# A change to a kernel

A Trainium2 kernel in raw Bass. Each change is traced through the code before it is run; then its result is given, and at the end why.

## The inputs

From the reference program:

~~~python
kernel_name = 'mk_prb_d1_jaxref_r4_b363d1'
_drawn_inputs = setup_inputs
def setup_inputs(seed: int=0):
    np.random.seed(seed)
    _w = jnp.asarray
    def _L0_attn_setup():
        import jax, jax.numpy as jnp
        import numpy as np
        BSZ, L, D, N = (2, 512, 256, 16)
        key = jax.random.key(seed)
        ks = jax.random.split(key, 6)
        x = jax.random.normal(ks[0], (BSZ, L, D), dtype=jnp.float32)
        A = -0.5 - 0.5 * jax.random.uniform(ks[1], (D, N), dtype=jnp.float32)
        s = 1.0 / np.sqrt(D)
        W_delta = jax.random.normal(ks[2], (D, D), dtype=jnp.float32) * s
        delta_bias = jnp.zeros((D,), dtype=jnp.float32)
        W_B = jax.random.normal(ks[3], (D * N, D), dtype=jnp.float32) * s
        W_C = jax.random.normal(ks[4], (D * N, D), dtype=jnp.float32) * s
        return {'x': x, 'A': A, 'W_delta': W_delta, 'delta_bias': delta_bias, 'W_B': W_B, 'W_C': W_C}
    _L0_attn_in = _L0_attn_setup()
    def _L0_ffn_setup():
        import jax, jax.numpy as jnp
        import numpy as np
        E = 8
        K = 2
        D = 256
        P = 1024
        key = jax.random.key(seed)
        ks = jax.random.split(key, 8)
        s = lambda fan_in: 1.0 / np.sqrt(fan_in)
        x = jax.random.normal(ks[0], (2, 512, D), dtype=jnp.float32)
        W1 = jax.random.normal(ks[1], (E, D, P), dtype=jnp.float32) * s(D)
        b1 = jax.random.normal(ks[2], (E, P), dtype=jnp.float32) * 0.01
        W2 = jax.random.normal(ks[3], (E, P, D), dtype=jnp.float32) * s(P)
        b2 = jax.random.normal(ks[4], (E, D), dtype=jnp.float32) * 0.01
        Wr = jax.random.normal(ks[5], (D, E), dtype=jnp.float32) * s(D)
        br = jax.random.normal(ks[6], (E,), dtype=jnp.float32) * 0.01
        return {'x': x, 'W1': W1, 'b1': b1, 'W2': W2, 'b2': b2, 'Wr': Wr, 'br': br}
    _L0_ffn_in = _L0_ffn_setup()
    _d = {'L0_attn_x': _L0_attn_in['x'], 'L0_attn_A': _L0_attn_in['A'], 'L0_attn_W_delta': _L0_attn_in['W_delta'], 'L0_attn_delta_bias': _L0_attn_in['delta_bias'], 'L0_attn_W_B': _L0_attn_in['W_B'], 'L0_attn_W_C': _L0_attn_in['W_C'], 'L0_ffn_W1': _L0_ffn_in['W1'], 'L0_ffn_b1': _L0_ffn_in['b1'], 'L0_ffn_W2': _L0_ffn_in['W2'], 'L0_ffn_b2': _L0_ffn_in['b2'], 'L0_ffn_Wr': _L0_ffn_in['Wr'], 'L0_ffn_br': _L0_ffn_in['br']}
    _x0 = _d['L0_attn_x']
    _d['L0_attn_x'] = jax.random.normal(jax.random.fold_in(jax.random.key(seed), 1), (2, 2048, 256), dtype=_x0.dtype)
    del _x0
    return _d
def setup_inputs(seed=0):
    import zlib
    import numpy as np
    out = dict(_drawn_inputs(seed))
    spreads = {'L0_attn_delta_bias': (0.0, 0.1)}
    factors = {'L0_ffn_b1': 38.052, 'L0_ffn_b2': 25.632, 'L0_ffn_br': 5.714}
    for name, (base, spread) in spreads.items():
        noise = np.random.default_rng([zlib.crc32(name.encode()), seed]).standard_normal(out[name].shape)
        drawn = base * np.exp(spread * noise) if base else spread * noise
        out[name] = jnp.asarray(drawn.astype(out[name].dtype))
    for name, factor in factors.items():
        out[name] = (out[name] * factor).astype(out[name].dtype)
    return out
~~~

## The kernel

This version passes the check below. Parts that the changes do not touch are left out, as marked.

~~~python
from contextlib import ExitStack
import concourse.bass as bass
import concourse.mybir as mybir
from concourse.alu_op_type import AluOpType as ALU
F32 = mybir.dt.float32
F16 = mybir.dt.float16
I32 = mybir.dt.int32
U32 = mybir.dt.uint32
ACT = mybir.ActivationFunctionType
AX = mybir.AxisListType
P = 128
B, L, D = 2, 2048, 256
T = B * L
N = 16
E = 8
F = 1024
KC = D // P
FC = F // P
NT = T // P
CH = 512
CT = CH // P
NCH = T // CH
RCH = L // CH
EPS = 1e-5
WSCALE = 64.0
BT = 256
BS = BT // P
NBLK = 2 * T // BT + E - 1
# ... lines 29 to 31 left out
TILES = KC * N
PIECE = 1024
NPIECE = 4
class Chain:
    def __init__(self, eng, sem):
        self.eng, self.sem, self.n = eng, sem, 0
    def run(self, ins):
        self.n += 1
        ins.then_inc(self.sem, 1)
        self.eng.wait_ge(self.sem, self.n)
def project_z(nc, keep, out, c, done):
    for hf in range(KC):
        k = 0
        for kc in range(KC):
            for a, b in ((0, 0), (0, 1), (1, 0)):
                k += 1
                ins = nc.tensor.matmul(out[hf][:], keep["Wd"][:, a, kc, hf * P:(hf + 1) * P],
                                       keep["xT"][:, bass.ds(c, 1), b, kc, :].squeeze(1),
                                       start=(k == 1), stop=(k == 3 * KC))
    ins.then_inc(done, 1)
def softplus_parts(nc, act, keep, src, z_ready, z_count, chain, chain_at, taken, ln_done):
    act.wait_ge(z_ready, z_count)
    for hf in range(KC):
        bias = keep["dbias"][:, hf:hf + 1]
        nc.scalar.activation(keep["zt"][:, hf], src[hf][:], ACT.Abs, scale=1.0 / WSCALE, bias=bias).then_inc(chain, 1)
        ins = nc.scalar.activation(keep["rel"][:, hf], src[hf][:], ACT.Relu, scale=1.0 / WSCALE, bias=bias)
        if taken is not None:
            ins.then_inc(taken, 1)
    act.wait_ge(chain, chain_at + KC)
    nc.scalar.activation(keep["zt"][:], keep["zt"][:], ACT.Exp, scale=-1.0).then_inc(chain, 1)
    act.wait_ge(chain, chain_at + (KC + 1))
    nc.scalar.activation(keep["zt"][:], keep["zt"][:], ACT.Ln, bias=1.0).then_inc(ln_done, 1)
def prologue(nc, io, keep, banks, ctx):
    def sb(name, shape, dt):
        return ctx.enter_context(nc.sbuf_tensor(name, shape, dt))
    def sem(name):
        return ctx.enter_context(nc.semaphore(name))
    GN = 2
    GW = GN * D
# ... lines 71 to 76 left out
    Wd = keep["Wd"]
# ... lines 78 to 93 left out
    rel, zt, dcur = keep["rel"], keep["zt"], keep["dcur"]
# ... lines 95 to 116 left out
    xt_done = [[sem(f"xt_done{par}{kc}") for kc in range(KC)] for par in range(2)]
# ... lines 118 to 123 left out
    z_chain = sem("z_chain")
# ... lines 125 to 128 left out
    WB = keep["WB"][:].rearrange("p h c n d -> p h c (n d)")
    WC = keep["WC"][:].rearrange("p h c n d -> p h c (n d)")
    xT = keep["xT"]
# ... lines 132 to 139 left out
    before = sb("before", [P, E], F32)
# ... lines 141 to 147 left out
    def xt_at(part, kc, i, par, lo=0, n=CH):
# ... lines 149 to 155 left out
    def _(sp):
# ... lines 157 to 164 left out
        with sp.Fori(0, NG // 2) as i:
            for par in range(2):
                at = i * (2 * GW) + par * GW
                sp.wait_ge(b_lo, i * 2 + (par + 1))
                sp.dma_start(stB[:, par], wb_v[:, :, bass.ds(at, GW)]).then_inc(b_in[par], 16)
                sp.wait_ge(c_lo, i * 2 + (par + 1))
                sp.dma_start(stC[:, par], wc_v[:, :, bass.ds(at, GW)]).then_inc(c_in[par], 16)
        sp.wait_ge(zero_set, 1)
        sp.dma_start(io["xs"].rearrange("(p r) d -> p r d", p=P),
                     zero[:].bitcast(F16).unsqueeze(1).broadcast_to([P, NSLOT // P, 2 * D])).then_inc(
                         keep["zeros_out"], 16)
    @block.gpsimd
    def _(pool):
# ... lines 178 to 202 left out
        def c_low(i):
            for par in range(2):
                pool.wait_ge(c_hi, i * 2 + (par + 1))
                at = i * (2 * GW) + par * GW
# ... lines 207 to 214 left out
        nc.gpsimd.tensor_tensor(dcur[:, 0], rel[:, 0], zt[:, 0], ALU.add).then_inc(delta_ready, 1)
        pool.wait_ge(delta_ready, 1)
    @block.scalar
    def _(act):
        act.wait_ge(small_in, 80)
        nc.scalar.activation(stWd[:], stWd[:], ACT.Copy, scale=WSCALE).then_inc(act_chain, 1)
        nc.scalar.activation(stWr[:], stWr[:], ACT.Copy, scale=WSCALE).then_inc(act_chain, 1)
        act.wait_ge(act_chain, 2)
        nc.scalar.activation(Wd[:, 0], stWd[:], ACT.Copy).then_inc(wd_hi, 1)
        nc.scalar.activation(Wr[:, 0], stWr[:], ACT.Copy).then_inc(wd_hi, 1)
        act.wait_ge(var_ready, 1)
        nc.scalar.activation(std[:], var[:], ACT.Sqrt).then_inc(std_ready, 1)
        def weight_group(i, par):
            at = i * (2 * GW) + par * GW
            act.wait_ge(b_in[par], i * 16 + 16)
            nc.scalar.activation(WB[:, 0, :, bass.ds(at, GW)], stB[:, par], ACT.Copy, scale=WSCALE).then_inc(b_hi, 1)
            act.wait_ge(c_in[par], i * 16 + 16)
            nc.scalar.activation(stC[:, par], stC[:, par], ACT.Copy, scale=WSCALE).then_inc(c_scaled, 1)
            act.wait_ge(c_scaled, i * 2 + (par + 1))
            nc.scalar.activation(WC[:, 0, :, bass.ds(at, GW)], stC[:, par], ACT.Copy).then_inc(c_hi, 1)
        def high_rows(i):
            for par in range(2):
                act.wait_ge(xn_ready, i * 2 + (par + 1))
                nc.scalar.activation(row_at(0, i, par), xcur[:, par], ACT.Copy).then_inc(row_hi, 1)
        def weights_and_copy(i, ahead):
# ... lines 240 to 244 left out
            nc.scalar.activation(xt_at(slice(0, 2), 0, i, 0), turned_parts(0, 0), ACT.Copy).then_inc(xt_done[0][0], 1)
# ... lines 246 to 254 left out
    def _(dve):
        v = nc.vector
        dve.sem_inc(b_lo, 2)
        for par, kc in ((0, 1), (1, 0), (1, 1)):
            dve.sem_inc(xt_done[par][kc], 1)
# ... lines 260 to 286 left out
        v.tensor_tensor(Wd[:, 1], stWd[:], Wd[:, 0], ALU.subtract).then_inc(wd_lo, 1)
        v.tensor_tensor(Wr[:, 1], stWr[:], Wr[:, 0], ALU.subtract).then_inc(wd_lo, 1)
        def normalise(i):
            for par in range(2):
                dve.wait_ge(row_lo, i * 2 + (par + 1))
                for q in range(CT):
                    t = i * (2 * CT) + (par * CT + q)
                    ins = v.tensor_scalar(xcur[:, par, q, :], xall[:, bass.ds(t, 1), :].rearrange("p a b -> p (a b)"),
                                          mean[:, bass.ds(t, 1)], rstd[:, bass.ds(t, 1)],
                                          ALU.subtract, ALU.mult)
                ins.then_inc(xn_ready, 1)
        def weights_and_copy(i, ahead):
            for par in range(2):
                at = i * (2 * GW) + par * GW
                dve.wait_ge(b_hi, i * 2 + (par + 1))
                v.scalar_tensor_tensor(WB[:, 1, :, bass.ds(at, GW)], stB[:, par], WSCALE, WB[:, 0, :, bass.ds(at, GW)],
                                       ALU.mult, ALU.subtract).then_inc(b_lo, 1)
            if ahead:
                normalise(i + 1)
            for par, kc in ((0, 1), (1, 0), (1, 1)):
                dve.wait_ge(xt_ready, i * (2 * KC) + (par * KC + kc + 1))
                v.tensor_scalar(xt_at(slice(0, 2), kc, i, par), turned_parts(par, kc), 1.0, None,
                                ALU.mult).then_inc(xt_done[par][kc], 1)
# ... lines 310 to 313 left out
        dve.wait_ge(sc_ready, NCH)
# ... lines 315 to 334 left out
        last = cs[:, :, NT - 1]
# ... lines 336 to 348 left out
        ch.run(v.tensor_tensor(off[:], off[:], before[:], ALU.subtract))
        ch.run(v.tensor_tensor(cs[:], cs[:], off[:].unsqueeze(2).broadcast_to([P, E, NT]), ALU.add))
        for k, oh in ((0, oh1), (1, oh2)):
            ch.run(v.tensor_tensor(tmp[:], oh[:], cs[:].rearrange("p e i -> p i e"), ALU.mult))
            ch.run(v.tensor_reduce(slotf[:, k, :], tmp[:], AX.X, ALU.add))
        ch.run(v.tensor_copy(keep["slot"][:], slotf[:]))
        ch.run(v.tensor_tensor(cmpe[:], endb[:].unsqueeze(1).broadcast_to([P, NBLK, E]),
                               blk[:].unsqueeze(2).broadcast_to([P, NBLK, E]), ALU.is_le))
        ch.run(v.tensor_reduce(ebf[:], cmpe[:], AX.X, ALU.add))
        ch.run(v.tensor_scalar(keep["eblk"][:], ebf[:], float(E - 1), None, ALU.min))
        dve.wait_ge(gap_exp, 1)
        ch.run(v.tensor_scalar(top[:], keep["w"][:, 1, :], 1.0, None, ALU.add))
        ch.run(v.reciprocal(keep["w"][:, 0, :], top[:]))
        ch.run(v.tensor_tensor(keep["w"][:, 1, :], keep["w"][:, 1, :], keep["w"][:, 0, :], ALU.mult))
    @block.tensor
    def _(pe):
        mm = nc.tensor.matmul
        pe.wait_ge(consts, 3)
        pe.wait_ge(wd_lo, 2)
        with pe.Fori(0, NCH // 2) as i:
            for par in range(2):
# ... lines 370 to 372 left out
                for kc in range(KC):
                    for b in range(2):
                        for q in range(CT):
                            t = bass.ds(i * (2 * CT) + (par * CT + q), 1)
                            ins = nc.tensor.transpose(turned_parts(par, kc)[:, b, q * P:(q + 1) * P],
                                                      rows[:, t, b, kc * P:(kc + 1) * P].squeeze(1), ident16[:])
                    ins.then_inc(xt_ready, 1)
            for par in range(2):
                for done in xt_done[par]:
                    pe.wait_ge(done, i + 2)
                for q in range(CT):
                    n = 0
                    for kc in range(KC):
                        for a, b in ((0, 0), (0, 1), (1, 0), (1, 1)):
                            n += 1
                            ins = mm(banks[6][:, bass.ds(i * (2 * CT * E) + (par * CT + q) * E, E)],
                                     xt_at(a, kc, i, par, q * P, P), Wr[:, b, kc, :],
                                     start=(n == 1), stop=(n == 4 * KC))
                ins.then_inc(sc_ready, 1)
        project_z(nc, keep, banks[4:6], 0, z_ready)
        pe.wait_ge(cnt_ready, 1)
        mm(banks[7][:, 0:E], tri[:], rowc[:], start=True, stop=True)
        mm(banks[7][:, E:2 * E], ones[:], rowc[:], start=True, stop=True).then_inc(cnt_sum, 1)
def expert_of(eng, keep, b):
    return eng.value_load(keep["eblk"][0:1, bass.ds(b, 1)], min_val=0, max_val=E - 1)
# ... lines 398 to 431 stand in the diff
    def sb(name, shape, dt):
# ... lines 433 to 443 stand in the diff
    state = sb("state", [P, TILES], F32)
# ... lines 445 to 457 stand in the diff
    w1 = xflat[:, 0:2048].bitcast(F16).rearrange("p (c h f) -> p c h f", c=KC, h=2)
    w2 = xflat[:, 2048:4096].bitcast(F16).rearrange("p (c h f d) -> p c h f d", c=2, h=2, f=FC // 2)
    h32 = xflat[:, 4096:6144].rearrange("p (f s) -> p f s", f=FC)
    hs = [xflat[:, 6144:8192].bitcast(F16).rearrange("p (a f s) -> p a f s", a=2, f=FC),
          xT[:, 0:2].rearrange("p r a c t -> p (r a c t)").rearrange("p (a f s) -> p a f s", a=2, f=FC)]
    gat = xT[:, 2:6].rearrange("p r a c t -> p (r a c t)").bitcast(F32).rearrange(
        "p (g q k d) -> p g q k d", g=2, q=CT, k=2)
    fb = [xT[:, 6].rearrange("p a c t -> p (a c t)").bitcast(F32).rearrange("p (q d) -> p q d", q=CT),
          stage[:, 3 * PIECE:4 * PIECE].rearrange("p (q d) -> p q d", q=CT)]
    a_ready = sem("a_ready")
    em1_done = sem("em1_done")
    ax_done = sem("ax_done")
    B_ready = sem("B_ready")
    C_ready = sem("C_ready")
    ux_done = sem("ux_done")
    h_done = sem("h_done")
    hc_done = sem("hc_done")
    c_taken = sem("c_taken")
    state_saved = sem("state_saved")
    x32_done = sem("x32_done")
    z_chain = sem("z_chain")
    ln_done = sem("ln_done")
    delta_done = sem("delta_done")
    piece_in = [sem("piece_in0"), sem("piece_in1")]
    piece_out = [sem("piece_out0"), sem("piece_out1")]
    p_scaled = sem("p_scaled")
# ... lines 484 to 491 stand in the diff
    y_out = [sem("y_out0"), sem("y_out1")]
    H_done = sem("H_done")
    gelu_done = sem("gelu_done")
    hi_done = sem("hi_done")
    lo_done = sem("lo_done")
    base_in = sem("base_in")
    base_out = sem("base_out")
    fb_in = [sem("fb_in0"), sem("fb_in1")]
    fb_out = [sem("fb_out0"), sem("fb_out1")]
# ... lines 501 to 507 stand in the diff
        return g // TILES, g % TILES // N, g % N
    def chunk_tokens(c):
        return slice(c * CT, (c + 1) * CT)
# ... lines 511 to 517 stand in the diff
    def _(sp):
        def load_piece(k):
            ex, pc, par = k // NPIECE, k % NPIECE, k % 2
            if k >= 2:
                sp.wait_ge(p_lo, k - 1)
            if pc < KC:
                sp.dma_start(wst[:, par, :], io["W1"][ex, pc * P:(pc + 1) * P, :]).then_inc(piece_in[par], 16)
            else:
                fc = (pc - KC) * (FC // 2)
                sp.dma_start(wst[:, par, :].rearrange("p (c d) -> p c d", d=D),
                             io["W2"][ex, fc * P:(fc + FC // 2) * P, :].rearrange("(c p) d -> p c d", p=P))\
# ... lines 529 to 533 left out
        def load_w1(b):
            ex = expert_of(sp, keep, b)
            if b >= 1:
                sp.wait_ge(H_done, b * PAIRS)
            if b >= 2:
                sp.wait_ge(gelu_done, (b - 1) * FC)
            sp.dma_start(w1, io["wsplit"][bass.ds(ex, 1), :, 0:KC].rearrange("a p c h f -> p (a c) h f"))\
                .then_inc(w1_in, 16)
            sp.dma_start(b1[:, b % 2], io["b1"][bass.ds(ex, 1)].rearrange("a p c -> p (a c)")).then_inc(w1_in, 16)
# ... lines 543 to 568 stand in the diff
            if i == 0:
                sp.wait_ge(C_ready, (NCH - 1) * TILES)
            if i >= 2:
                sp.wait_ge(fb_out[i % 2], i // 2 * 16)
            if i == NCH - 2:
                sp.wait_ge(base_out, (NCH - 1) * 16)
            sp.dma_start(fb[i % 2], io["mid"][:, chunk_tokens(i), :]).then_inc(fb_in[i % 2], 16)
        def store_rows(i):
            sp.wait_ge(row_added, (i + 1) * 2 * CT)
            sp.dma_start(io["out_tok"][:, chunk_tokens(i), :], fb[i % 2]).then_inc(fb_out[i % 2], 16)
        load_piece(0)
        load_piece(1)
        for g in range(TILE_N):
            c, s = divmod(g, TILES)
            if g >= 3 and g % 2 == 1 and (g - 3) // 2 < SPLITS:
                k = (g - 3) // 2
                store_piece(k)
                if k + 2 < SPLITS:
                    load_piece(k + 2)
            if g == 2 * SPLITS + 4:
                for par in range(2):
                    sp.wait_ge(piece_out[par], SPLITS // 2 * 16)
                sp.wait_ge(scattered, 2 * NT * 16)
                load_slots(0)
                load_slots(1)
                load_w1(0)
                load_w2(0)
            if s == 20:
# ... lines 597 to 615 stand in the diff
            part = finish_part(g - 5)
# ... lines 617 to 623 stand in the diff
        sp.wait_ge(fb_out[1], (NCH // 2 - 1) * 16)
        sp.wait_ge(base_out, NCH * 16)
    @block.scalar
    def _(act):
        def exp_tile(g):
            c, hf, n = tile(g)
            if n == 0:
                act.wait_ge(delta_done, c * KC + hf if c else hf)
            if g >= AR:
                act.wait_ge(h_done, g - AR + 1)
            nc.scalar.activation(aexp[:, g % AR], dcur[:, hf, :], ACT.Exp,
# ... lines 635 to 643 stand in the diff
            nc.scalar.activation(state[:, s:s + 1], hb[:, g % HR, CH - 1:CH], ACT.Copy).then_inc(state_saved, 1)
        def scale_piece(k):
            par = k % 2
            act.wait_ge(piece_in[par], (k // 2 + 1) * 16)
            nc.scalar.activation(wst[:, par, :], wst[:, par, :], ACT.Copy, scale=WSCALE).then_inc(p_scaled, 1)
        def high_piece(k):
            par = k % 2
            if k >= 2:
                act.wait_ge(piece_out[par], k // 2 * 16)
            act.wait_ge(p_scaled, k + 1)
            nc.scalar.activation(whl[:, par, 0, :], wst[:, par, :], ACT.Copy).then_inc(p_hi, 1)
# ... lines 655 to 689 stand in the diff
        for g in range(LEAD):
            exp_tile(g)
        for g in range(LEAD - 1):
# ... lines 693 to 704 stand in the diff
                else:
                    high_piece(g // 2)
            if g >= 1 and z_part(g - 1) is not None:
# ... lines 708 to 720 stand in the diff
            if c or hf:
                pool.wait_ge(ax_done, c * TILES + hf * N - N if c == 0 else (c - 1) * TILES + hf * N + N)
            nc.gpsimd.tensor_tensor(x32[:, hf], xT[:, c, 0, hf], xT[:, c, 1, hf], ALU.add).then_inc(x32_done, 1)
# ... lines 724 to 734 stand in the diff
                pool.wait_ge(ln_done, c)
            nc.gpsimd.tensor_tensor(dcur[:, hf], rel[:, hf], zt[:, hf], ALU.add).then_inc(delta_done, 1)
        def low_piece(k):
            par = k % 2
            pool.wait_ge(p_hi, k + 1)
            nc.gpsimd.tensor_tensor(whl[:, par, 1, :], wst[:, par, :], whl[:, par, 0, :],
                                    ALU.subtract).then_inc(p_lo, 1)
        def low_h(b, q):
            fs = slice(q * (FC // 2), (q + 1) * (FC // 2))
            pool.wait_ge(hi_done, b * 2 + q + 1)
            nc.gpsimd.tensor_tensor(hs[b % 2][:, 1, fs, :], h32[:, fs, :], hs[b % 2][:, 0, fs, :],
                                    ALU.subtract).then_inc(lo_done, 1)
        def gather(i, j):
            q, k = j // 2, j % 2
            if j == 0:
                if i == 0:
                    for par in range(2):
                        pool.wait_ge(y_out[par], (NBLK + 1 - par) // 2 * 16)
                if i >= 2:
                    pool.wait_ge(row_added, (i - 1) * 2 * CT)
            t = i * CT + q
# ... lines 756 to 760 left out
        for g in range(TILE_N):
            c, s = divmod(g, TILES)
            times_x(g)
            if s == 2:
                add_delta(c, 1)
            if s == 5:
                restore_x(c, 1)
            if s == 22 and c + 1 < NCH:
# ... lines 769 to 801 stand in the diff
            first = c % RCH == 0
            saved = (c // RCH * (RCH - 1) + c % RCH - 1) * TILES + s + 1
            if g >= HR:
                cp = (g - HR) // TILES
                if cp % RCH != RCH - 1:
# ... lines 807 to 821 stand in the diff
        def acc_op(g):
            c, hf, n = tile(g)
            if n == 0:
                return
# ... lines 826 to 848 stand in the diff
            if j == 0:
                dve.wait_ge(gathered[i % 2], (i // 2 + 1) * 2 * CT * 16)
                if i == NCH - 1:
                    dve.wait_ge(base_in, NCH * 16)
                else:
                    dve.wait_ge(fb_in[i % 2], (i // 2 + 1) * 16)
            t = i * CT + q
            if k == 1:
                dve.wait_ge(row_added, i * 2 * CT + j - CT + 1)
            v.scalar_tensor_tensor(rows[:, q], gat[:, i % 2, q, k], keep["w"][:, k, t:t + 1], rows[:, q],
                                   ALU.mult, ALU.add).then_inc(row_added, 1)
# ... lines 860 to 867 stand in the diff
                ux_op(g + 1)
            scan_op(g)
            if g >= 1:
                acc_op(g - 1)
# ... lines 872 to 883 stand in the diff
    @block.tensor
    def _(pe):
        mm = nc.tensor.matmul
        def project(bank, W, g, done):
            c, hf, n = tile(g)
            k = 0
            for kc in range(KC):
                for a, b in ((0, 0), (0, 1), (1, 0)):
                    k += 1
                    ins = mm(bank[:], W[:, a, kc, n, hf * P:(hf + 1) * P], xT[:, c, b, kc, :],
# ... lines 894 to 975 stand in the diff
                project_z(*z_part(g))
        for half in range(2):
            turn_rows(NCH - 1, half)
def program(nc, io):
    io["xs"] = nc.dram_tensor("xs", [NSLOT, 2 * D], F16).ap()
    io["ys"] = nc.dram_tensor("ys", [NSLOT, D], F32).ap()
    io["mid"] = nc.dram_tensor("mid", [P, NT, D], F32).ap()
    io["wsplit"] = nc.dram_tensor("wsplit", [E, P, NPIECE, 2, PIECE], F16).ap()
    io["x_tok"] = io["x"].rearrange("b (i p) d -> p (b i) d", p=P)
    io["out_tok"] = io["out"].rearrange("b (i p) d -> p (b i) d", p=P)
    with ExitStack() as ctx:
        keep = {}
        def kp(name, shape, dt):
            keep[name] = ctx.enter_context(nc.sbuf_tensor(f"k_{name}", shape, dt))
        kp("WB", [P, 2, KC, N, D], F16)
        kp("WC", [P, 2, KC, N, D], F16)
        kp("xT", [P, NCH, 2, KC, CH], F16)
        kp("Wd", [P, 2, KC, D], F16)
        kp("rel", [P, KC, CH], F32)
        kp("zt", [P, KC, CH], F32)
        kp("dcur", [P, KC, CH], F32)
# ... lines 997 to 1000 left out
        kp("ident16", [P, P], F16)
        kp("zero", [P, D], F32)
        kp("w", [P, 2, NT], F32)
        kp("slot", [P, 2, NT], U32)
        kp("eblk", [P, NBLK], I32)
        kp("x", [P, NT, D], F32)
        keep["rows"] = keep["x"][:].bitcast(F16).rearrange("p t (a d) -> p t a d", a=2)
        keep["zeros_out"] = ctx.enter_context(nc.semaphore("zeros_out"))
        banks = [ctx.enter_context(nc.psum_tensor(f"bank{i}", [P, 512], F32)) for i in range(8)]
        with ExitStack() as c1:
            prologue(nc, io, keep, banks, c1)
        with ExitStack() as c1:
            scan_and_experts(nc, io, keep, banks, c1)
def kernel(**inputs):
# ... lines 1015 to 1018 left out
    arrays = {
# ... lines 1020 to 1023 left out
        "WBT": a["L0_attn_W_B"].reshape(D, N, D).transpose(2, 1, 0).reshape(D, N * D),
# ... lines 1025 to 1040 left out
~~~

## The check

Each version is built for the chip and then run in the instruction-level simulator with its race detector on. The run must end, and the outputs must be finite and agree with the reference within bounds. A version can fail by a data race, a semaphore race, a deadlock, NaN or inf, wrong values, a read of memory that it has not written, or a refusal by the build. The simulator fills memory that was never written with NaN and refuses most reads of bytes that still belong to an earlier tile. The race detector takes semaphore waits and drains, with what follows from them, as order. Queue order serves between TensorE's matmuls and transposes, except in the row-tile case below; on another engine it does not order a compute instruction's write after an earlier compute instruction's read, whatever the distance. It also counts as data races, when nothing orders them, two engines on one PSUM bank and 32-partition quadrant, reads included; two matmuls from different row tiles of one tiling mode into one bank and quadrant; and two Pool instructions in which different Q7 cores both read or both write the same 16 partitions, the cores being counted from each operand's start partition. A wait on an engine's compute instruction covers its earlier compute instructions. Most reads of SBUF or PSUM bytes last written under another tensor's name are refused, padding included.

## Change 1, to the kernel above

~~~diff
--- before.py
+++ after.py
@@ -398,34 +398,46 @@
 TILE_N = NCH * TILES
 E0 = 74
 STEP = 4
-F0 = E0 + STEP * NBLK + 3
+E_END = E0 + STEP * NBLK
+F0 = E_END + 6
 SPLITS = E * NPIECE
 def block_at(g, shift):
     b, r = divmod(g - E0 - shift, STEP)
     return b if r == 0 and 0 <= b < NBLK else None
 def turn_block(g):
-    return 0 if g == E0 - 1 else block_at(g, 1 - STEP) if g > E0 else None
-def down_block(g):
-    return block_at(g, 2 + STEP)
+    return 0 if g == E0 - 2 else block_at(g, -STEP) if g >= E0 else None
+def down_part(g):
+    for s in range(BS):
+        b = block_at(g, STEP + 2 + s)
+        if b is not None:
+            return b, s
+    return None
 def z_part(g):
     c, s = divmod(g, TILES)
     return (c + 1, (s - 13) // 4) if s in (13, 17) and c + 1 < NCH else None
 def row_part(g):
     c, s = divmod(g, TILES)
     return (c - 1, (s - 5) // 4) if s in (5, 9) and c >= 1 else None
-def shared_bank_uses():
+def turn_bank_uses():
     order = []
     for g in range(TILE_N):
         if turn_block(g) is not None:
             order.append(("turn", turn_block(g)))
-        if down_block(g) is not None:
-            order.append(("down", down_block(g)))
         if row_part(g) is not None:
             order.append(("row",) + row_part(g))
         if z_part(g) is not None:
             order.append(("z",) + z_part(g))
     order += [("row", NCH - 1, 0), ("row", NCH - 1, 1)]
     return {name: i for i, name in enumerate(order)}
+def tile_banks(always, spare):
+    last, bank, before = {}, [], []
+    for g in range(TILE_N):
+        allowed = always + ([spare] if g < E0 - 2 or g >= E_END else [])
+        pick = min(allowed, key=lambda k: last.get(k, -1))
+        bank.append(pick)
+        before.append(last.get(pick))
+        last[pick] = g
+    return bank, before
 def expert_of(eng, keep, b):
     return eng.value_load(keep["eblk"][0:1, b:b + 1], min_val=0, max_val=E - 1)
 def scan_and_experts(nc, io, keep, banks, ctx):
@@ -433,11 +445,10 @@
         return ctx.enter_context(nc.sbuf_tensor(name, shape, dt))
     def sem(name):
         return ctx.enter_context(nc.semaphore(name))
-    AR, ER, XR, HR, BR, CR = 6, 2, 2, 3, 3, 2
+    AR, MR, HR = 6, 5, 3
     LEAD = AR - 1
     aexp = sb("aexp", [P, AR, CH], F32)
-    em1 = sb("em1", [P, ER, CH], F32)
-    ax = sb("ax", [P, XR, CH], F32)
+    ax = sb("ax", [P, MR, CH], F32)
     hb = sb("hb", [P, HR, CH], F32)
     x32 = sb("x32", [P, KC, CH], F32)
     ysum = sb("ysum", [P, 2, KC, CH], F32)
@@ -445,13 +456,16 @@
     base = sb("base", [P, CT, D], F32)
     stage = sb("stage", [P, 4 * PIECE], F32)
     b1 = sb("b1", [P, 2, FC], F32)
-    Bps, Cps, Hps, Sps = banks[0:3], banks[3:5], banks[5:7], banks[7]
+    xbt1 = sb("xbt1", [P, 2, KC, BT], F16)
+    Hps, Yps, Tps = banks[4:6], banks[6], banks[7]
+    b_bank, b_before = tile_banks([0, 1], 4)
+    c_bank, c_before = tile_banks([2, 3], 5)
     xT, WB, WC, A = keep["xT"], keep["WB"], keep["WC"], keep["A"]
     rel, zt, dcur, xrows = keep["rel"], keep["zt"], keep["dcur"], keep["x"]
     wst = stage[:, 0:2 * PIECE].rearrange("p (r f) -> p r f", r=2)
     whl = stage[:, 2 * PIECE:4 * PIECE].bitcast(F16).rearrange("p (r h f) -> p r h f", r=2, h=2)
     xb = stage[:, 0:PIECE].bitcast(F16).rearrange("p (r s d) -> p r s d", r=2, s=BS)
-    xbt = stage[:, PIECE:PIECE + 512].bitcast(F16).rearrange("p (a c s) -> p a c s", a=2, c=KC)
+    xbt = [stage[:, PIECE:PIECE + 512].bitcast(F16).rearrange("p (a c s) -> p a c s", a=2, c=KC), xbt1[:]]
     b2 = stage[:, PIECE + 512:2 * PIECE].rearrange("p (r d) -> p r d", r=2)
     yo = stage[:, 2 * PIECE:3 * PIECE].rearrange("p (r s d) -> p r s d", r=2, s=BS)
     xflat = xrows[:].rearrange("p t d -> p (t d)")
@@ -484,8 +498,10 @@
     p_hi = sem("p_hi")
     p_lo = sem("p_lo")
     scattered = sem("scattered")
-    shared_made = sem("shared_made")
-    shared_taken = sem("shared_taken")
+    turn_made = sem("turn_made")
+    turn_taken = sem("turn_taken")
+    y_made = sem("y_made")
+    y_taken = sem("y_taken")
     w1_in = sem("w1_in")
     w2_in = sem("w2_in")
     xb_in = [sem("xb_in0"), sem("xb_in1")]
@@ -501,7 +517,7 @@
     gathered = [sem("gathered0"), sem("gathered1")]
     row_added = sem("row_added")
     PAIRS = FC // 2
-    USE = shared_bank_uses()
+    USE = turn_bank_uses()
     ys_v = io["ys"].rearrange("(b s p) d -> p b s d", s=BS, p=P)
     xs_v = io["xs"].rearrange("(b s p) d -> p b s d", s=BS, p=P)
     def tile(g):
@@ -511,7 +527,7 @@
     def products(g):
         return g + 1 - (g // N + 1)
     def finish_part(g):
-        i, r = divmod(g - F0, 3)
+        i, r = divmod(g - F0, 2)
         return (i, r) if 0 <= i < NCH else None
     block = ctx.enter_context(nc.Block())
     @block.sync
@@ -543,26 +559,26 @@
         def load_w2(b):
             ex = expert_of(sp, keep, b)
             if b >= 1:
-                sp.wait_ge(shared_made, USE["down", b - 1] + 1)
+                sp.wait_ge(y_made, b)
             if b >= 2:
-                sp.wait_ge(shared_taken, USE["down", b - 2] + 1)
+                sp.wait_ge(y_taken, b - 1)
             sp.dma_start(w2.rearrange("p c h f d -> p c h (f d)"),
                          io["wsplit"][bass.ds(ex, 1), :, KC:NPIECE].rearrange("a p c h f -> p (a c) h f"))\
                 .then_inc(w2_in, 16)
             sp.dma_start(b2[:, b % 2], io["b2"][bass.ds(ex, 1), :].broadcast_to([P, D])).then_inc(w2_in, 16)
         def load_slots(b):
             if b >= 2:
-                sp.wait_ge(shared_made, USE["turn", b - 2] + 1)
+                sp.wait_ge(turn_made, USE["turn", b - 2] + 1)
             sp.dma_start(xb[:, b % 2], xs_v[:, b]).then_inc(xb_in[b % 2], 16)
         def store_block(b):
-            sp.wait_ge(shared_taken, USE["down", b] + 1)
+            sp.wait_ge(y_taken, b + 1)
             sp.dma_start(ys_v[:, b], yo[:, b % 2]).then_inc(y_out[b % 2], 16)
         def load_base(c):
             if c >= 1:
                 sp.wait_ge(base_out, c * 16)
             sp.dma_start(base[:], io["x_tok"][:, chunk_tokens(c), :]).then_inc(base_in, 16)
         def store_base(c):
-            sp.wait_ge(shared_taken, USE["row", c, 1] + 1)
+            sp.wait_ge(turn_taken, USE["row", c, 1] + 1)
             dst = io["mid"] if c < NCH - 1 else io["out_tok"]
             sp.dma_start(dst[:, chunk_tokens(c), :], base[:]).then_inc(base_out, 16)
         def load_rows(i):
@@ -597,19 +613,18 @@
                 load_base(c)
             if s == 10 and c >= 1:
                 store_base(c - 1)
-            b = block_at(g, 1)
+            b = block_at(g, 2)
             if b is not None and b + 1 < NBLK:
                 load_w1(b + 1)
-            b = block_at(g, 2)
             if b is not None and b + 3 < NBLK:
                 load_slots(b + 3)
-            if b == 0:
-                load_slots(2)
-            b = block_at(g, 3 + STEP)
+            b = block_at(g, STEP + 4)
             if b is not None:
-                store_block(b)
                 if b + 1 < NBLK:
                     load_w2(b + 1)
+                store_block(b)
+            if g == E0:
+                load_slots(2)
             part = finish_part(g)
             if part is not None and part[1] == 0 and part[0] < NCH - 1:
                 load_rows(part[0])
@@ -617,7 +632,7 @@
             if part is not None and part[1] == 0 and part[0] < NCH - 1:
                 store_rows(part[0])
         for i in range(NCH - 1):
-            if F0 + 3 * i + 5 >= TILE_N:
+            if F0 + 2 * i + 5 >= TILE_N:
                 store_rows(i)
         store_base(NCH - 1)
         sp.wait_ge(fb_out[0], NCH // 2 * 16)
@@ -635,9 +650,9 @@
                                  scale=A[:, hf, n:n + 1]).then_inc(a_ready, 1)
         def less_one(g):
             act.wait_ge(a_ready, g + 1)
-            if g >= ER:
-                act.wait_ge(ax_done, g - ER + 1)
-            nc.scalar.activation(em1[:, g % ER], aexp[:, g % AR], ACT.Copy, bias=-1.0).then_inc(em1_done, 1)
+            if g >= MR:
+                act.wait_ge(ux_done, g - MR + 1)
+            nc.scalar.activation(ax[:, g % MR], aexp[:, g % AR], ACT.Copy, bias=-1.0).then_inc(em1_done, 1)
         def save_state(g):
             act.wait_ge(h_done, g + 1)
             s = g % TILES
@@ -655,35 +670,35 @@
         def take_z(c, hf):
             if hf == 0:
                 act.wait_ge(delta_done, (c - 1) * KC + 1)
-            act.wait_ge(shared_made, USE["z", c, hf] + 1)
+            act.wait_ge(turn_made, USE["z", c, hf] + 1)
             bias = keep["dbias"][:, hf:hf + 1]
-            nc.scalar.activation(zt[:, hf], Sps[:], ACT.Abs, scale=1.0 / WSCALE, bias=bias).then_inc(z_chain, 1)
-            nc.scalar.activation(rel[:, hf], Sps[:], ACT.Relu, scale=1.0 / WSCALE, bias=bias).then_inc(shared_taken, 1)
+            nc.scalar.activation(zt[:, hf], Tps[:], ACT.Abs, scale=1.0 / WSCALE, bias=bias).then_inc(z_chain, 1)
+            nc.scalar.activation(rel[:, hf], Tps[:], ACT.Relu, scale=1.0 / WSCALE, bias=bias).then_inc(turn_taken, 1)
         def softplus(c):
             act.wait_ge(z_chain, (c - 1) * (KC + 1) + KC)
             nc.scalar.activation(zt[:], zt[:], ACT.Exp, scale=-1.0).then_inc(z_chain, 1)
             act.wait_ge(z_chain, c * (KC + 1))
             nc.scalar.activation(zt[:], zt[:], ACT.Ln, bias=1.0).then_inc(ln_done, 1)
         def take_x(b):
-            act.wait_ge(shared_made, USE["turn", b] + 1)
+            act.wait_ge(turn_made, USE["turn", b] + 1)
+            if b >= 2:
+                act.wait_ge(H_done, (b - 1) * PAIRS)
+            nc.scalar.activation(xbt[b % 2].rearrange("p a c s -> p (a c s)"), Tps[:].bitcast(F16),
+                                 ACT.Copy).then_inc(turn_taken, 1)
+        def gelus(b, q):
+            act.wait_ge(w1_in, (b + 1) * 32)
             if b >= 1:
-                act.wait_ge(H_done, b * PAIRS)
-            nc.scalar.activation(xbt.rearrange("p a c s -> p (a c s)"), Sps[:].bitcast(F16),
-                                 ACT.Copy).then_inc(shared_taken, 1)
-        def gelus(b):
-            act.wait_ge(w1_in, (b + 1) * 32)
-            for fc in range(FC):
+                act.wait_ge(lo_done, (b - 1) * 2 + q + 1)
+            for fc in range(q * (FC // 2), (q + 1) * (FC // 2)):
                 if fc % 2 == 0:
                     act.wait_ge(H_done, b * PAIRS + fc // 2 + 1)
-                if fc % (FC // 2) == 0 and b >= 1:
-                    act.wait_ge(lo_done, (b - 1) * 2 + fc // (FC // 2) + 1)
                 nc.scalar.activation(h32[:, fc, :], Hps[fc // 2 % 2][:, fc % 2 * BT:(fc % 2 + 1) * BT],
                                      ACT.Gelu_apprx_tanh, bias=b1[:, b % 2, fc:fc + 1],
                                      scale=1.0 / WSCALE).then_inc(gelu_done, 1)
         def high_h(b, q):
             act.wait_ge(gelu_done, b * FC + (q + 1) * (FC // 2))
             if b >= 2:
-                act.wait_ge(shared_made, USE["down", b - 2] + 1)
+                act.wait_ge(y_made, b - 1)
             fs = slice(q * (FC // 2), (q + 1) * (FC // 2))
             nc.scalar.activation(hs[b % 2][:, 0, fs, :], h32[:, fs, :], ACT.Copy).then_inc(hi_done, 1)
         act.wait_ge(keep["zeros_out"], 16)
@@ -693,12 +708,23 @@
             less_one(g)
         for g in range(TILE_N):
             c, s = divmod(g, TILES)
-            if g + LEAD < TILE_N:
+            first, second = block_at(g, 1), block_at(g, 2)
+            if first is not None:
+                gelus(first, 0)
+                high_h(first, 0)
+            if second is not None:
+                gelus(second, 1)
+                high_h(second, 1)
+                if g - 1 + LEAD < TILE_N:
+                    exp_tile(g - 1 + LEAD)
+            if g >= 1 and (g - 1) // TILES % RCH != RCH - 1:
+                save_state(g - 1)
+            if g >= 1 and turn_block(g - 1) is not None:
+                take_x(turn_block(g - 1))
+            if first is None and g + LEAD < TILE_N:
                 exp_tile(g + LEAD)
             if g + LEAD - 1 < TILE_N:
                 less_one(g + LEAD - 1)
-            if g >= 1 and (g - 1) // TILES % RCH != RCH - 1:
-                save_state(g - 1)
             if g < 2 * SPLITS:
                 if g % 2 == 0:
                     scale_piece(g // 2)
@@ -708,13 +734,6 @@
                 take_z(*z_part(g - 1))
                 if z_part(g - 1)[1] == KC - 1:
                     softplus(c + 1)
-            if g >= 1 and turn_block(g - 1) is not None:
-                take_x(turn_block(g - 1))
-            b = block_at(g, 0)
-            if b is not None:
-                gelus(b)
-                for q in range(2):
-                    high_h(b, q)
     @block.gpsimd
     def _(pool):
         def restore_x(c, hf):
@@ -724,11 +743,9 @@
         def times_x(g):
             c, hf, n = tile(g)
             pool.wait_ge(em1_done, g + 1)
-            if g >= XR:
-                pool.wait_ge(ux_done, g - XR + 1)
             if n == 0:
                 pool.wait_ge(x32_done, c * KC + hf + 1)
-            nc.gpsimd.tensor_tensor(ax[:, g % XR], em1[:, g % ER], x32[:, hf], ALU.mult).then_inc(ax_done, 1)
+            nc.gpsimd.tensor_tensor(ax[:, g % MR], ax[:, g % MR], x32[:, hf], ALU.mult).then_inc(ax_done, 1)
         def add_delta(c, hf):
             pool.wait_ge(a_ready, (c - 1) * TILES + hf * N + N if c else 1)
             if c:
@@ -769,33 +786,33 @@
                 add_delta(c + 1, 0)
             if s == 23 and c + 1 < NCH:
                 restore_x(c + 1, 0)
-            if g >= 3 and g % 2 == 1 and (g - 3) // 2 < SPLITS:
-                low_piece((g - 3) // 2)
+            if g >= 4 and g % 2 == 0 and (g - 4) // 2 < SPLITS:
+                low_piece((g - 4) // 2)
             if g < 2 * NT:
                 i, k = g // 2, g % 2
                 nc.gpsimd.indirect_dma_start(
                     out=io["xs"], out_offset=bass.IndirectOffsetOnAxis(keep["slot"][:, k, i:i + 1], 0),
                     in_=keep["rows"][:, i].rearrange("p a d -> p (a d)"), in_offset=None).then_inc(scattered, 16)
-            b = block_at(g, 3)
-            if b is not None:
-                for q in range(2):
+            for q in range(2):
+                b = block_at(g, 5 + q)
+                if b is not None:
                     low_h(b, q)
             part = finish_part(g)
             if part is not None:
-                for j in range(part[1] * 3, min(part[1] * 3 + 3, 2 * CT)):
+                for j in range(part[1] * CT, (part[1] + 1) * CT):
                     gather(part[0], j)
-        for g in range(TILE_N, F0 + 3 * NCH):
+        for g in range(TILE_N, F0 + 2 * NCH):
             part = finish_part(g)
-            for j in range(part[1] * 3, min(part[1] * 3 + 3, 2 * CT)):
+            for j in range(part[1] * CT, (part[1] + 1) * CT):
                 gather(part[0], j)
     @block.vector
     def _(dve):
         v = nc.vector
         def ux_op(g):
-            bank = Bps[g % BR][:]
+            bank = banks[b_bank[g]][:]
             dve.wait_ge(ax_done, g + 1)
             dve.wait_ge(B_ready, g + 1)
-            v.tensor_tensor(bank, ax[:, g % XR], bank, ALU.mult).then_inc(ux_done, 1)
+            v.tensor_tensor(bank, ax[:, g % MR], bank, ALU.mult).then_inc(ux_done, 1)
         def scan_op(g):
             c, s = divmod(g, TILES)
             dve.wait_ge(ux_done, g + 1)
@@ -807,15 +824,15 @@
                     dve.wait_ge(state_saved, (cp // RCH * (RCH - 1) + cp % RCH) * TILES + (g - HR) % TILES + 1)
             if not first:
                 dve.wait_ge(state_saved, saved)
-            v.tensor_tensor_scan(hb[:, g % HR], aexp[:, g % AR], Bps[g % BR][:],
+            v.tensor_tensor_scan(hb[:, g % HR], aexp[:, g % AR], banks[b_bank[g]][:],
                                  0.0 if first else state[:, s:s + 1], ALU.mult, ALU.add).then_inc(h_done, 1)
         def hc_op(g):
             c, hf, n = tile(g)
-            bank = Cps[g % CR][:]
+            bank = banks[c_bank[g]][:]
             dve.wait_ge(C_ready, g + 1)
             dve.wait_ge(h_done, g + 1)
             if n == 0 and c >= 2:
-                dve.wait_ge(shared_made, USE["row", c - 2, 1] + 1)
+                dve.wait_ge(turn_made, USE["row", c - 2, 1] + 1)
             dst, done = (ysum[:, c % 2, hf], c_taken) if n == 0 else (bank, hc_done)
             v.scalar_tensor_tensor(dst, hb[:, g % HR], keep["rA"][:, hf, n:n + 1], bank, ALU.mult,
                                    ALU.mult).then_inc(done, 1)
@@ -826,23 +843,23 @@
             dve.wait_ge(hc_done, products(g))
             dve.wait_ge(c_taken, g)
             dst = ysum[:, c % 2, hf]
-            v.tensor_tensor(dst, dst, Cps[g % CR][:], ALU.add).then_inc(c_taken, 1)
+            v.tensor_tensor(dst, dst, banks[c_bank[g]][:], ALU.add).then_inc(c_taken, 1)
         def take_y(b):
-            dve.wait_ge(shared_made, USE["down", b] + 1)
+            dve.wait_ge(y_made, b + 1)
             if b >= 2:
                 dve.wait_ge(y_out[b % 2], b // 2 * 16)
-            v.scalar_tensor_tensor(yo[:, b % 2], Sps[:].rearrange("p (s d) -> p s d", d=D), 1.0 / WSCALE,
+            v.scalar_tensor_tensor(yo[:, b % 2], Yps[:].rearrange("p (s d) -> p s d", d=D), 1.0 / WSCALE,
                                    b2[:, b % 2].unsqueeze(1).broadcast_to([P, BS, D]), ALU.mult,
-                                   ALU.add).then_inc(shared_taken, 1)
+                                   ALU.add).then_inc(y_taken, 1)
         def add_rows(c, half):
             if half == 0:
                 dve.wait_ge(base_in, (c + 1) * 16)
                 if c == NCH - 1:
                     dve.wait_ge(row_added, NCH * 2 * CT)
-            dve.wait_ge(shared_made, USE["row", c, half] + 1)
+            dve.wait_ge(turn_made, USE["row", c, half] + 1)
             dst = base[:, half * 2:half * 2 + 2].rearrange("p q d -> p (q d)")
-            v.scalar_tensor_tensor(dst, Sps[:], 1.0 / (WSCALE * WSCALE), dst, ALU.mult,
-                                   ALU.add).then_inc(shared_taken, 1)
+            v.scalar_tensor_tensor(dst, Tps[:], 1.0 / (WSCALE * WSCALE), dst, ALU.mult,
+                                   ALU.add).then_inc(turn_taken, 1)
         def add_expert(i, j):
             q, k = j % CT, j // CT
             rows = base if i == NCH - 1 else fb[i % 2]
@@ -860,8 +877,8 @@
         ux_op(0)
         for g in range(TILE_N):
             c, s = divmod(g, TILES)
-            if g >= 1 and down_block(g - 1) is not None:
-                take_y(down_block(g - 1))
+            if block_at(g, STEP + 4) is not None:
+                take_y(block_at(g, STEP + 4))
             if g >= 1 and row_part(g - 1) is not None:
                 add_rows(*row_part(g - 1))
             if g + 1 < TILE_N:
@@ -872,12 +889,12 @@
             hc_op(g)
             part = finish_part(g - 3)
             if part is not None:
-                for j in range(part[1] * 3, min(part[1] * 3 + 3, 2 * CT)):
+                for j in range(part[1] * CT, (part[1] + 1) * CT):
                     add_expert(part[0], j)
         acc_op(TILE_N - 1)
-        for g in range(TILE_N, F0 + 3 * NCH + 3):
+        for g in range(TILE_N, F0 + 2 * NCH + 3):
             part = finish_part(g - 3)
-            for j in range(part[1] * 3, min(part[1] * 3 + 3, 2 * CT)):
+            for j in range(part[1] * CT, (part[1] + 1) * CT):
                 add_expert(part[0], j)
         for half in range(2):
             add_rows(NCH - 1, half)
@@ -894,82 +911,93 @@
                              start=(k == 1), stop=(k == 3 * KC))
             ins.then_inc(done, 1)
         def project_b(g):
-            if g >= BR:
-                pe.wait_ge(h_done, g - BR + 1)
-            project(Bps[g % BR], WB, g, B_ready)
+            if b_before[g] is not None:
+                pe.wait_ge(h_done, b_before[g] + 1)
+            if g >= E_END and b_bank[g] == 4:
+                pe.wait_ge(gelu_done, NBLK * FC)
+            project(banks[b_bank[g]], WB, g, B_ready)
         def project_c(g):
-            if g >= CR:
-                pe.wait_ge(c_taken, g - CR + 1)
-            project(Cps[g % CR], WC, g, C_ready)
-        def shared_free(use):
+            if c_before[g] is not None:
+                pe.wait_ge(c_taken, c_before[g] + 1)
+            if g >= E_END and c_bank[g] == 5:
+                pe.wait_ge(gelu_done, NBLK * FC)
+            project(banks[c_bank[g]], WC, g, C_ready)
+        def turn_free(use):
             if USE[use] >= 1:
-                pe.wait_ge(shared_taken, USE[use])
+                pe.wait_ge(turn_taken, USE[use])
         def turn(b):
             pe.wait_ge(xb_in[b % 2], (b // 2 + 1) * 16)
-            shared_free(("turn", b))
+            turn_free(("turn", b))
             for a in range(2):
                 for kc in range(KC):
                     for s in range(BS):
                         at = (a * KC + kc) * BS + s
-                        ins = nc.tensor.transpose(Sps[:].bitcast(F16)[:, at * P:(at + 1) * P],
+                        ins = nc.tensor.transpose(Tps[:].bitcast(F16)[:, at * P:(at + 1) * P],
                                                   xb[:, b % 2, s, (a * KC + kc) * P:(a * KC + kc + 1) * P],
                                                   keep["ident16"][:])
-            ins.then_inc(shared_made, 1)
-        def hidden(b):
-            pe.wait_ge(shared_taken, USE["turn", b] + 1)
-            pe.wait_ge(w1_in, (b + 1) * 32)
-            for fc in range(FC):
-                if fc % 2 == 0 and (b or fc >= 4):
+            ins.then_inc(turn_made, 1)
+        def hidden(b, q):
+            if q == 0:
+                pe.wait_ge(turn_taken, USE["turn", b] + 1)
+                pe.wait_ge(w1_in, (b + 1) * 32)
+                if b == 0:
+                    pe.wait_ge(h_done, max(g for g in range(E0) if b_bank[g] == 4) + 1)
+                    pe.wait_ge(c_taken, max(g for g in range(E0) if c_bank[g] == 5) + 1)
+            for fc in range(q * (FC // 2), (q + 1) * (FC // 2)):
+                if fc % 2 == 0 and (b or q):
                     pe.wait_ge(gelu_done, b * FC + fc - 2)
                 k = 0
                 for kc in range(KC):
                     for a, c in ((0, 0), (0, 1), (1, 0)):
                         k += 1
                         ins = mm(Hps[fc // 2 % 2][:, fc % 2 * BT:(fc % 2 + 1) * BT], w1[:, kc, a, fc * P:(fc + 1) * P],
-                                 xbt[:, c, kc, :], start=(k == 1), stop=(k == 3 * KC))
+                                 xbt[b % 2][:, c, kc, :], start=(k == 1), stop=(k == 3 * KC))
                 if fc % 2 == 1:
                     ins.then_inc(H_done, 1)
-        def down(b):
-            pe.wait_ge(w2_in, (b + 1) * 32)
-            pe.wait_ge(lo_done, b * 2 + 2)
-            shared_free(("down", b))
-            for s in range(BS):
-                k = 0
-                for fc in range(FC):
-                    for a, c in ((0, 0), (0, 1), (1, 0)):
-                        k += 1
-                        ins = mm(Sps[:, s * D:(s + 1) * D], hs[b % 2][:, a, fc, s * P:(s + 1) * P],
-                                 w2[:, fc // (FC // 2), c, fc % (FC // 2), :], start=(k == 1), stop=(k == 3 * FC))
-            ins.then_inc(shared_made, 1)
+        def down(b, s):
+            if s == 0:
+                pe.wait_ge(w2_in, (b + 1) * 32)
+                pe.wait_ge(lo_done, b * 2 + 2)
+                if b >= 1:
+                    pe.wait_ge(y_taken, b)
+            k = 0
+            for fc in range(FC):
+                for a, c in ((0, 0), (0, 1), (1, 0)):
+                    k += 1
+                    ins = mm(Yps[:, s * D:(s + 1) * D], hs[b % 2][:, a, fc, s * P:(s + 1) * P],
+                             w2[:, fc // (FC // 2), c, fc % (FC // 2), :], start=(k == 1), stop=(k == 3 * FC))
+            if s == BS - 1:
+                ins.then_inc(y_made, 1)
         def project_z(c, hf):
-            shared_free(("z", c, hf))
+            turn_free(("z", c, hf))
             k = 0
             for kc in range(KC):
                 for a, b in ((0, 0), (0, 1), (1, 0)):
                     k += 1
-                    ins = mm(Sps[:], keep["Wd"][:, a, kc, hf * P:(hf + 1) * P], xT[:, c, b, kc, :],
+                    ins = mm(Tps[:], keep["Wd"][:, a, kc, hf * P:(hf + 1) * P], xT[:, c, b, kc, :],
                              start=(k == 1), stop=(k == 3 * KC))
-            ins.then_inc(shared_made, 1)
+            ins.then_inc(turn_made, 1)
         def turn_rows(c, half):
             pe.wait_ge(c_taken, (c + 1) * TILES)
-            shared_free(("row", c, half))
+            turn_free(("row", c, half))
             for q in range(2):
                 for hf in range(KC):
                     t = (half * 2 + q) * P
-                    ins = nc.tensor.transpose(Sps[:, q * D + hf * P:q * D + (hf + 1) * P],
+                    ins = nc.tensor.transpose(Tps[:, q * D + hf * P:q * D + (hf + 1) * P],
                                               ysum[:, c % 2, hf, t:t + P], keep["ident"][:])
-            ins.then_inc(shared_made, 1)
+            ins.then_inc(turn_made, 1)
         project_b(0)
         for g in range(TILE_N):
             if g + 1 < TILE_N:
                 project_b(g + 1)
             project_c(g)
-            if block_at(g, 0) is not None:
-                hidden(block_at(g, 0))
+            for q in range(2):
+                if block_at(g, q) is not None:
+                    hidden(block_at(g, q), q)
             if turn_block(g) is not None:
                 turn(turn_block(g))
-            if down_block(g) is not None:
-                down(down_block(g))
+            if down_part(g) is not None:
+                down(*down_part(g))
             if row_part(g) is not None:
                 turn_rows(*row_part(g))
             if z_part(g) is not None:
~~~

### Trace

1. Hunks in order.
- Constants: `E_END` = 74+4·39 = 230, `F0` 233→236. `turn_block`, `down_part`, `turn_bank_uses` and `tile_banks` are new or changed.
- Buffers: `em1` goes, `ax` takes 5 slots, `xbt1` is new. `Hps` = banks 4,5; `Yps` = 6; `Tps` = 7. B tiles use 0,1 plus spare 4; C tiles use 2,3 plus spare 5.
- Semaphores: `shared_*` splits into `turn_*` and `y_*`.
- `finish_part` uses 2 parts per chunk instead of 3.
- SP: load and store places and waits move.
- ACT: `less_one` writes `ax`, `gelus` is cut in two, loop order changes.
- Pool: `times_x` works in place, `low_piece`, `low_h` and the `gather` parts shift.
- DVE: bank names, `take_y` place, `add_expert` parts of CT.
- PE: bank waits, `hidden` and `down` in halves.

2. Schedule with numbers. TILE_N = 256. `turn(0)` is at g=72 and `turn(b)` at 70+4b. `hidden(b,q)` is at 74+4b+q, `gelus(b,q)` at 75+4b+q, `low_h(b,q)` at 79+4b+q, `down(b,s)` at 80+4b+s, `take_y(b)` at 82+4b. Block 38 ends with down at 232, 233 and take_y at 234, before F0=236.

3. Does `tile_banks` let a bank be overwritten while in use? Tiles 0..71 rotate over 0,1,4, so tile 71 has bank 4. From 72 to 229 there are two banks with `b_before` = g-2. Tile 230 takes bank 4 with before = 71. `project_b(g+1)` then waits for scan(g-1), which DVE reaches before `ux_op(g+1)`, so no cycle forms. `hidden(0,0)` waits `h_done` ≥ 72 and `c_taken` ≥ 72, covering the last scan and product users of banks 4 and 5. On the way back, `pe.wait_ge(gelu_done, NBLK * FC)` holds tile 230 for 312 gelus. The last comes from ACT iteration 228, while PE asks in iteration 229. Closed.

4. Is `ax` safe with three engines on one slot? `less_one(g)` waits `ux_done` ≥ g-4, so ux(g-5) has read the slot. Pool waits `em1_done` ≥ g+1 and DVE waits `ax_done` ≥ g+1. For g=5, slot 0 is rewritten after ux(0). `aexp` is rewritten after scan(g-6), which follows less_one(g-6) through `em1_done`, `ax_done` and `ux_done`. The chain is complete.

5. Does ACT skip an exp tile? At g=75, `first` is block 0, so exp_tile(80) is skipped and less_one(79) uses an exp issued at 74. At g=76, exp_tile(80) then exp_tile(81) run. Counts stay in tile order.

6. Halved gelus. hidden(b,1) at fc=4 waits `gelu_done` ≥ 8b+2, supplied by gelus(b,0) in ACT iteration 75+4b. gelus(b,1) waits `lo_done` ≥ 2(b-1)+2, supplied by Pool iteration 76+4b after times_x(76+4b), whose less_one ran in ACT iteration 72+4b. No cycle. `xbt[b % 2]` is rewritten after `H_done` ≥ 4(b-1), which covers hidden(b-2).

7. `Tps` uses. Turns fall on s%4==2 (after the first, s=8); rows on s=5,9; z on 13,17. PE emits turn, row, z in the order of `turn_bank_uses`, and each use waits `turn_taken` of all earlier ones, so ACT and DVE increments cannot interchange. The z at s=13 is taken in ACT iteration s=14 without anything from the blocked turn at s=14. `Yps` is held by `pe.wait_ge(y_taken, b)`. Its two column halves finish in turn, so the second `start` clears bits only over finished sums, which agrees with the Trainium skill's PSUM page.

8. SP places. `load_slots(2)` at 74 waits for turn(0) at PE 72. load_w1(b+1) at 76+4b waits hidden(b,1) at PE 75+4b. load_w2(b+1) at 82+4b waits down(b) made at PE 81+4b, and store_block(b) waits take_y(b) at DVE 82+4b. Each precedes its consumer.

9. Space, in bytes per partition. The kept tensors printed sum to 147,356. The left-out lines 997 to 1000 must also hold the small tables `A`, `rA`, `dbias` and `ident`, about 776 by their uses. The scan tensors are 12288+10240+6144+4096+8192+128+4096+16384+64+2048 = 63,680. The total is about 211,812 against about 208 KiB (the SBUF page). It appears to fit; unseen shapes leave a small doubt.

10. Finish phase. `divmod(g - F0, 2)` with gathers `range(part[1] * CT, (part[1] + 1) * CT)` gives chunk i its gathers in Pool iterations 236+2i and 237+2i. DVE uses `finish_part(g - 3)`, so add_expert(i,0..3) is in iteration 239+2i and add_expert(i,4..7) in 240+2i. Everything ends at 254, so the two tail loops are empty. Eight `row_added` increments per chunk remain.

11. Does the recycling of the `gat` halves still turn? gather(i,0) for i ≥ 2 has `pool.wait_ge(row_added, (i - 1) * 2 * CT)`. For i=2 that is `row_added` ≥ 8: all of add_expert(0,·). gather(2,0) is in Pool iteration 240, after times_x(240).
- add_expert(0,0..3) is in DVE iteration 239 and brings `row_added` to 4.
- add_expert(0,4..7) is in DVE iteration 240.

12. What precedes those adds in DVE iteration 240? The printed order is `ux_op(g + 1)`, `scan_op(g)`, `acc_op(g - 1)`, `hc_op(g)`, then `part = finish_part(g - 3)`. With g+1 = 241 < 256, ux_op(241) runs `dve.wait_ge(ax_done, g + 1)`, that is `ax_done` ≥ 242. Only times_x increments `ax_done`, once per tile, so value 242 needs times_x(241).

13. Where is times_x(241)? It opens Pool iteration 241, after gather(2,0) of iteration 240. Pool stands at `row_added` ≥ 8 with the value 4; DVE stands at `ax_done` ≥ 242 with the value 241. Each needs an instruction behind the other's wait. No other engine increments `row_added` or `ax_done`.

14. Could the earlier layout's numbers contradict this? With three parts, the last adds of chunk 0 were in DVE iteration F0+5 and gather(2,0) in Pool iteration F0+6. The ux needed there was tile F0+6, whose times_x opens that same Pool iteration before the gather. One iteration of distance made it work; with two parts the distance is zero.

15. Weighing. The cycle at iteration 240 depends on no timing and is met on every schedule. The rings of steps 3 to 8 close, and the space sum fits narrowly, so nothing found comes before it. The forecast is that the run stops late in the scan, with Pool before gather(2,0) and DVE before ux_op(241).

Verdict before the run: it deadlocks (chance of passing: 3 in 100).

### Result

The version deadlocked.

~~~text
DeadlockException: Deadlock detected!
simulate(): machine quiescent with 18 timeline(s) still parked — deadlock:
  Core 0: PL waits for DVE, DVE waits for PL.
  The program has branches, so an instruction said to be still to come may never run.
  Core 0: PL is stuck at I-7522 (RegisterMove, just before kernel.py:773): row_added (Sem184) is 4 and must be >= 8. DVE I-10846 (TensorScalarPtr, kernel.py:875) would add 1, but comes 8 instructions after I-10833, where DVE is stuck; 59 more instructions would add to it.
  Core 0: DVE is stuck at I-10833 (EventSemaphore, just before kernel.py:815): ax_done (Sem142) is 241 and must be >= 242. PL I-7534 (TensorTensor, kernel.py:748) would add 1, but comes 8 instructions after I-7522
~~~

## Trying a fix

Steps 11 to 13 found it: Pool's `row_added` 4 of 8, DVE's `ax_done` 241 of 242. The adds must come one DVE iteration earlier. Same slip on SP: `load_rows(2)` at 240 precedes `store_rows(0)` at 241, whose `fb_out[0]` it awaits; the store needs 239.

~~~diff
--- before.py
+++ after.py
@@ -629,9 +629,9 @@
             if part is not None and part[1] == 0 and part[0] < NCH - 1:
                 load_rows(part[0])
-            part = finish_part(g - 5)
+            part = finish_part(g - 3)
             if part is not None and part[1] == 0 and part[0] < NCH - 1:
                 store_rows(part[0])
         for i in range(NCH - 1):
-            if F0 + 2 * i + 5 >= TILE_N:
+            if F0 + 2 * i + 3 >= TILE_N:
                 store_rows(i)
         store_base(NCH - 1)
@@ -888,11 +888,11 @@
                 acc_op(g - 1)
             hc_op(g)
-            part = finish_part(g - 3)
+            part = finish_part(g - 2)
             if part is not None:
                 for j in range(part[1] * CT, (part[1] + 1) * CT):
                     add_expert(part[0], j)
         acc_op(TILE_N - 1)
-        for g in range(TILE_N, F0 + 2 * NCH + 3):
-            part = finish_part(g - 3)
+        for g in range(TILE_N, F0 + 2 * NCH + 2):
+            part = finish_part(g - 2)
             for j in range(part[1] * CT, (part[1] + 1) * CT):
                 add_expert(part[0], j)
~~~

The second half of chunk i's adds moves to DVE iteration 239+2i and needs `times_x(240+2i)`, which opens the Pool iteration of `gather(i+2,0)`. SP stores chunk i at 239+2i and loads chunk i+2 at 240+2i. The last adds fall at 253 and the last such store at 251, so the tails stay empty. No buffer or count changes. The remaining risk is a race or wrong value that the stop hid, which seems modest. Chance of passing: 86 in 100.

The patched version passed the check.

The run confirms that the four edits together pass in the simulator (the version was not run on a chip); no hunk was tested alone. The patch cures the fault. It gives up one iteration between gathers and adds. "The adds must come one DVE iteration earlier" is too strong: gathers one Pool iteration later would do. "The store needs 239" is false: 240, ahead of `load_rows(2)`, would serve.

## Why change 1 failed

The rule, from the code, is that a wait must not stand ahead of an instruction that its own increment needs, whether on the same queue or through another engine.

The second hang, on SP, breaks the same rule within one queue; no message printed it, and it is counted from the code. Before the change, three parts per chunk put `store_rows(0)` at `F0`+5 and `load_rows(2)` at `F0`+6.

A chip would hang too (not run): the Trainium skill's "Debugging Trainium Hangs" names unsatisfiable waits as a cause.

The trace in hindsight. The forecast was right, and steps 11 to 13 decided it. Step 3 is false in "From 72 to 229 there are two banks with `b_before` = g-2": tiles 72 and 73 have 69 and 70, which is g-3; g-2 starts at 74. The trace never followed SP's `load_rows(2)` against `store_rows(0)`, a second certain hang, which the patched version removes. Step 9 rested on left-out lines 997 to 1000; the build settles that the space fits.

To carry over. When a software-pipelined loop gets fewer iterations per chunk but keeps its lag, recompute for each queue in which iteration a two-slot buffer's release is issued and in which its reuse wait stands, and what the releasing engine must pass first.
